# A change to a kernel

A Trainium2 kernel in raw Bass. Each change is traced through the code before it is run; then its result is given, and at the end why.

## The inputs

The reference program's inputs, by name, type and shape:

~~~text
L0_attn_x: float32 [8, 512, 128]
L0_attn_W_qkv: float32 [384, 128]
L0_attn_W_out: float32 [128, 128]
L0_ffn_W_r: float32 [128, 128]
L0_ffn_W_k: float32 [128, 128]
L0_ffn_W_v: float32 [128, 128]
L0_ffn_mu_r: float32 [128]
L0_ffn_mu_k: float32 [128]
~~~

## The kernel

This version passes the check below. Parts that the changes do not touch are left out, as marked.

~~~python
import concourse.bass as bass
from concourse import mybir
from contextlib import ExitStack
B, T, D = 8, 512, 128
H, HD = 16, 8
G = 4
NG = H // G
NB = T // 128
NN = B * NG
PARTS = 3
KR = PARTS * PARTS * HD
KM = KR + PARTS
VW = 32
# ... lines 14 to 27 stand in the diff
        def sb(name, shape, dt=f32):
            return ctx.enter_context(nc.sbuf_tensor(name, shape, dt))
        def sem(name):
            return ctx.enter_context(nc.semaphore(name))
        ident = sb("ident", [128, 128])
        ident_b = sb("ident_b", [128, 128], bf16)
        mask = sb("mask", [128, 128])
# ... lines 35 to 41 stand in the diff
        wo_t = sb("wo_t", [128, 128])
        ffn_t = sb("ffn_t", [128, 3, 128])
        mu = sb("mu", [128, 2])
        mu_rest = sb("mu_rest", [128, 2])
        z_all = sb("z_all", [128, B * NB, 128])
        v_all = sb("v_all", [128, B * NB, 128])
        stats = sb("stats", [128, B * NB, 6])
        mean = sb("mean", [128, B * NB])
        rstd = sb("rstd", [128, B * NB])
# ... lines 51 to 61 stand in the diff
        ka = sb("ka", [KM, NG, G * T], bf16)
        vs = sb("vs", [128, NG, NB, G, VW])
        probs = sb("probs", [128, 2, 10, 512])
        nmax = sb("nmax", [128, 2, G * NB])
        nmax_rest = sb("nmax_rest", [128, G * NB])
        nsplit = sb("nsplit", [128, 2, 128], bf16)
        nmax_t = sb("nmax_t", [PARTS * G * NB, 2, 128], bf16)
        o_raw = sb("o_raw", [128, T])
        den_inv = sb("den_inv", [128, NB, G])
        o_tok = sb("o_tok", [128, NB, H, HD])
        o_t = sb("o_t", [128, T])
        x1 = sb("x1", [128, 2, NB, 128])
# ... lines 74 to 103 stand in the diff
        mid_done = [sem(f"mid_done_{u}") for u in "qk"]
        lo_done = [sem(f"lo_done_{u}") for u in "qk"]
        parked = [[sem(f"parked_{u}{s}") for s in range(2)] for u in "qk"]
        qk_ld = [sem(f"qk_ld{c}") for c in range(NG)]
        max_ld = [sem(f"max_ld{c}") for c in range(NG)]
# ... lines 109 to 122 stand in the diff
                    step(b, c)
            with eng.Fori(1, B - 1) as b:
                for c in range(NG):
                    step(b, c)
            for c in range(NG):
                step(B - 1, c)
        def ahead(b, c, lead):
            bb, cc = b + (c + lead) // NG, (c + lead) % NG
            n = NG * bb + cc
            if isinstance(n, int) and not 0 <= n < NN:
                return None
            return n, bb, cc
# ... lines 135 to 166 stand in the diff
                    n, bb, cc = g
                    if not isinstance(b, int) or b >= 0:
                        sp.wait_ge(S["p2_ready"], 10 * (n - 3))
                    def rows(parts, lo, hi):
                        return parts[bb, cc, lo:hi].rearrange("a (d g) t -> (a d) (g t)", g=G)
                    for r in range(PARTS):
                        at = 24 * r
                        sp.dma_start(ka[at:at + 24, cc, :], rows(k_parts, 0, 3)).then_inc(qk_ld[cc], 16)
                        n1 = 3 - r
                        sp.dma_start(qa[at:at + 8 * n1, cc, :], rows(q_parts, r, 3)).then_inc(qk_ld[cc], 16)
                        if r:
                            sp.dma_start(qa[at + 8 * n1:at + 24, cc, :], rows(q_parts, 0, r)).then_inc(qk_ld[cc], 16)
                g = ahead(b, c, 2)
                if g:
                    n, bb, cc = g
                    sp.wait_ge(S["mt_ready"], n + 1)
                    for p in range(PARTS):
                        sp.dma_start(qa[KR + p:KR + p + 1, cc, :].rearrange("o (x q) -> o x q", q=128),
                                     nmax_t[16 * p:16 * p + 16, cc % 2, :]).then_inc(max_ld[cc], 16)
# ... lines 186 to 226 stand in the diff
                    pe.wait_ge(qk_ld[cc], 16 * 8 * (bb + 1))
                if not (isinstance(n, int) and n == 0 and t < 2):
                    pe.wait_ge(S["p1_reduced"], 6 * n + t - 1)
                i, g0, heads, per = P1[t]
                keys = 128 * (i + 1)
                for h in range(heads):
                    at = 512 * (h // per) + keys * (h % per)
# ... lines 234 to 267 left out
            def av(g, j):
                n, bb, cc = g
# ... lines 270 to 272 left out
                    pe.wait_ge(S["o_ready"], n)
                for h in range(G):
                    mm = pe.matmul(ps_o[32 * h:32 * h + 32, 128 * j:T], vs[:, cc, j, h, :],
# ... lines 276 to 287 stand in the diff
                pe.transpose(ps_m[:, 0:64].bitcast(bf16), nsplit[:, cc % 2, :], ident_b[:, :]).then_inc(S["mt_ps"], 1)
            def o_transposes(g):
                n, bb, cc = g
                pe.wait_ge(S["o_ready"], n + 1)
                for j in range(NB):
                    mm = pe.transpose(ps_m[:, 128 * j:128 * j + 128], o_raw[:, 128 * j:128 * j + 128], ident[:, :])
                mm.then_inc(S["ot_raw_ps"], 1)
            def step(b, c):
                new, scored, mult, maxed, post = (ahead(b, c, k) for k in (4, 2, 1, 3, 0))
# ... lines 297 to 302 left out
                def pv(j):
                    if mult:
# ... lines 305 to 320 stand in the diff
                p1(2)
                p2(4)
# ... lines 323 to 330 stand in the diff
                    mm.then_inc(S["otok_ps"], 1)
                p1(4)
# ... lines 333 to 337 left out
                if post and c == NG - 1:
                    pe.wait_ge(S["ot_ready"], post[1] + 1)
                    for j in range(NB):
                        mm = pe.matmul(ps_m[:, 128 * j:128 * j + 128], o_t[:, 128 * j:128 * j + 128],
                                       wo_t[:, :], start=True, stop=True)
                    mm.then_inc(S["y_ps"], 1)
# ... lines 344 to 417 stand in the diff
                    if not scored:
                        return
                    n, bb, cc = scored
                    for t in range(t0, t1):
                        if t == 0 and not (isinstance(n, int) and n < 2):
                            act.wait_ge(S["av_done"], n - 1)
                        act.wait_ge(S["p2_ready"], 10 * n + t + 1)
                        act.activation(probs[:, cc % 2, t, :], bank[t % 2][:, :], ACT.Exp,
                                       scale=SCALE).then_inc(S["exp_done"], 1)
                exps(0, 7)
                if post and c == NG - 1:
                    act.wait_ge(S["otok_ps"], post[1] + 1)
                    act.wait_ge(S["y_ps"], post[1])
                    copy(o_t[:, :], ps_m[:, :]).then_inc(S["ot_ready"], 1)
                exps(7, 9)
                if mult:
# ... lines 434 to 436 left out
                    copy(o_raw[:, :], ps_o[:, :]).then_inc(S["o_ready"], 1)
                exps(9, 10)
            groups(act, step)
            def root(k):
# ... lines 441 to 488 stand in the diff
                    if not new:
                        return
                    n, bb, cc = new
                    if t == 0 and not (isinstance(n, int) and n < 2):
                        dve.wait_ge(S["ns_ready"], n - 1)
                    dve.wait_ge(S["p1_ready"], 6 * n + t + 1)
                    i, g0, heads, per = P1[t]
                    keys = 128 * (i + 1)
                    src = wide[t % 2][:, 0:512 * (heads // per)].rearrange("p (k n) -> p k n", n=512)[:, :, 0:keys * per]
                    dst = nmax[:, cc % 2, :].rearrange("p (g i) -> p g i", i=NB)[:, g0:g0 + heads, i]
                    if per > 1:
# ... lines 500 to 512 stand in the diff
                    o = ps_m[:, :].rearrange("p (j g w) -> p j g w", j=NB, g=G)
                    dve.wait_ge(S["ot_raw_ps"], n + 1)
                    dve.wait_ge(S["o_normed"], n)
                    dve.wait_ge(S["otok_ps"], bb)
                    dve.reciprocal(den_inv[:, :, :], o[:, :, :, HD]).then_inc(S["den_ready"], 1)
# ... lines 518 to 525 stand in the diff
                        dve.wait_ge(S["z_in"], 16)
                    dve.wait_ge(S["y_ps"], bb + 1)
                    z = z_all[:, bass.ds(bb * NB, NB), :]
                    dve.tensor_tensor(z, ps_m[:, :].rearrange("p (i d) -> p i d", i=NB), z, ALU.add).then_inc(S["z_ready"], 1)
                    dve.wait_ge(S["z_ready"], bb + 1)
                    for j in range(NB):
                        dve.bn_stats(stats[:, bass.ds(bb * NB + j, 1), :].rearrange("p a k -> p (a k)"),
                                     z_all[:, bass.ds(bb * NB + j, 1), :].rearrange("p a d -> p (a d)")).then_inc(S["z_stats"], 1)
            groups(dve, step)
            chain = [0]
            def link(ins):
                chain[0] += 1
                ins.then_inc(S["norm_chain"], 1)
                dve.wait_ge(S["norm_chain"], chain[0])
            def norms(k):
# ... lines 541 to 547 left out
                dve.tensor_tensor(var[:, :], var[:, :], half[:, :], ALU.add).then_inc(S["var_ready"], 1)
                dve.wait_ge(S["std_ready"], k)
                dve.reciprocal(rstd[:, :], std[:, :]).then_inc(S["norm_ready"], 1)
                dve.wait_ge(S["norm_ready"], k)
            dve.wait_ge(S["z_stats"], B * NB)
            norms(1)
            def normalise(n, j, dst):
# ... lines 555 to 594 stand in the diff
        def _(pool):
# ... lines 596 to 613 stand in the diff
                    n, bb, cc = new
                    if not (isinstance(n, int) and n < 4):
                        wait(S["av_done"], n - 3)
                    src = v_all[:, bass.ds(bb * NB, NB), 32 * cc:32 * cc + 32].rearrange("p j (g d) -> p j g d", g=G)
                    pool.tensor_copy(vs[:, cc, :, :, 0:HD], src).then_inc(S["v_slot"], 1)
                if maxed:
                    n, bb, cc = maxed
                    nm, rest_, parts = nmax[:, cc % 2, :], nmax_rest[:, :], nsplit[:, cc % 2, :]
                    wait(S["p1_reduced"], 6 * n + 6)
# ... lines 623 to 631 left out
                if scored:
                    n, bb, cc = scored
# ... lines 634 to 637 left out
                    wait(S["exp_done"], 10 * n + 8)
                    keep_causal(probs[:, cc % 2, 0:8, 0:128])
                    keep_causal(probs[:, cc % 2, 4:8, 384:512])
# ... lines 641 to 658 stand in the diff
    angles = np.outer(np.arange(T, dtype=np.float32), freqs.astype(np.float32)).astype(np.float32)
    d_of_row = np.arange(128) // G % HD
    cos = np.cos(angles).T[d_of_row // 2]
    sin = np.sin(angles).T[d_of_row // 2] * np.where(d_of_row % 2, 1.0, -1.0)[:, None]
    eye = np.eye(128)
    causal = np.triu(np.full((128, 128), NEG), 1)
    return {n: np.ascontiguousarray(a, dtype=np.float32)
            for n, a in (("rope_cos", cos), ("rope_sin", sin), ("eye", eye), ("causal", causal))}
def kernel(L0_attn_x, L0_attn_W_qkv, L0_attn_W_out, L0_ffn_W_r, L0_ffn_W_k, L0_ffn_W_v, L0_ffn_mu_r, L0_ffn_mu_k):
    import numpy as _np
    import concourse.bacc as _bacc
    from concourse import mybir as _mybir
# ... lines 671 to 678 stand in the diff
        args.append(nc.dram_tensor(f"in_{name}", a.shape, _mybir.dt.from_np(a.dtype), kind="ExternalInput").ap())
    for name in ("q_parts", "k_parts"):
        args.append(nc.dram_tensor(name, (B, NG, PARTS, 32, T), _mybir.dt.bfloat16, kind="Internal").ap())
    args.append(nc.dram_tensor("out_0", (B, T, D), _mybir.dt.float32, kind="ExternalOutput").ap())
# ... lines 683 to 685 left out
~~~

## The check

Each version is built for the chip and then run in the instruction-level simulator with its race detector on. The run must end, and the outputs must be finite and agree with the reference within bounds. A version can fail by a data race, a semaphore race, a deadlock, NaN or inf, wrong values, a read of memory that it has not written, or a refusal by the build. The simulator fills memory that was never written with NaN and refuses most reads of bytes that still belong to an earlier tile. The race detector takes semaphore waits and drains, with what follows from them, as order. Queue order serves between TensorE's matmuls and transposes, except in the row-tile case below; on another engine it does not order a compute instruction's write after an earlier compute instruction's read, whatever the distance. It also counts as data races, when nothing orders them, two engines on one PSUM bank and 32-partition quadrant, reads included; two matmuls from different row tiles of one tiling mode into one bank and quadrant; and two Pool instructions in which different Q7 cores both read or both write the same 16 partitions, the cores being counted from each operand's start partition. A wait on an engine's compute instruction covers its earlier compute instructions. Most reads of SBUF or PSUM bytes last written under another tensor's name are refused, padding included.

## Change 1, to the kernel above

~~~diff
--- before.py
+++ after.py
@@ -14,14 +14,14 @@
 EPS = 1e-5
 NEG = -3.0e38
 SCALE = float(HD) ** -0.5
-def attention_block(nc, x, w_qkv, w_out, w_r, w_k, w_v, mu_r, mu_k, rope_cos, rope_sin, eye, causal,
+TWO_ONES = 1.0019378662109375
+def attention_block(nc, x, x_t, w_q, w_k, w_v, w_out, w_ffn, mu_r, mu_k, rope_cos, rope_sin, eye, causal,
                     q_parts, k_parts, out):
     f32 = mybir.dt.float32
     bf16 = mybir.dt.bfloat16
     ALU = mybir.AluOpType
     ACT = mybir.ActivationFunctionType
     AX = mybir.AxisListType
-    x_rows = x.rearrange("b (i p) d -> b p i d", p=128)
     out_rows = out.rearrange("b (i p) d -> b p i d", p=128)
     ctx = ExitStack()
     with ctx:
@@ -35,7 +35,6 @@
         mask_b = sb("mask_b", [128, 128], bf16)
         cos = sb("cos", [128, T])
         sin = sb("sin", [128, T])
-        w_rows = sb("w_rows", [128, 7, 128])
         wq_t = sb("wq_t", [128, 2, 128])
         wk_t = sb("wk_t", [128, 2, 128])
         wv_t = sb("wv_t", [128, 128])
@@ -51,11 +50,11 @@
         half = sb("half", [128, B * NB])
         var = sb("var", [128, B * NB])
         std = sb("std", [128, B * NB])
-        x_in = sb("x_in", [128, 2, NB, 128])
+        shift = sb("shift", [128, B * NB])
         xt = sb("xt", [128, 2, T])
         rot_a = sb("rot_a", [128, 2, T])
         rot_b = sb("rot_b", [128, 2, T])
-        rot = sb("rot", [128, 2, T])
+        rot = sb("rot", [128, 2, 2, T])
         rest = sb("rest", [128, 2, T])
         split = sb("split", [128, 2, 2, PARTS, T], bf16)
         qa = sb("qa", [KM, NG, G * T], bf16)
@@ -74,30 +73,28 @@
         x1_t = sb("x1_t", [128, 2, T + 1])
         scaled = sb("scaled", [128, 2, T])
         mixed = sb("mixed", [128, 2, 2, T])
-        k_relu = sb("k_relu", [128, T])
+        k_relu = sb("k_relu", [128, 2, T])
         k_sq = sb("k_sq", [128, 2, T])
-        gate_e = sb("gate_e", [128, T])
-        gate_d = sb("gate_d", [128, T])
-        gate = sb("gate", [128, T])
+        gate = sb("gate", [128, 2, T])
         gated = sb("gated", [128, T])
         bank = [ctx.enter_context(nc.psum_tensor(f"bank{i}", [128, 512], f32)) for i in range(2)]
         wide = [ctx.enter_context(nc.psum_tensor(f"wide{i}", [128, 1024], f32)) for i in range(2)]
         ps_o = ctx.enter_context(nc.psum_tensor("ps_o", [128, 512], f32))
         ps_m = ctx.enter_context(nc.psum_tensor("ps_m", [128, 512], f32))
-        ps_x = ps_m
         ps_qk = [wide[0][:, 0:512], wide[0][:, 512:1024], wide[1][:, 0:512], wide[1][:, 512:1024]]
-        ps_v = ps_o
+        ps_v = [ps_o, ps_m]
+        ps_x1t, ps_fv = bank, [ps_o, ps_m]
+        ps_k, ps_r = [wide[s][:, 0:512] for s in range(2)], [wide[s][:, 512:1024] for s in range(2)]
         S = {n: sem(n) for n in (
-            "weights_in consts_in z_in mu_in fills ident_cast w_ps w_ready mu_ready "
-            "xt_ps xt_ready proj_done q_mul qs_mul k_mul ks_mul q_ps qs_ps k_ps ks_ps "
-            "v_ps v_ready "
+            "weights_in late_weights_in consts_in rope_in z_in mu_in fills ka_ones ident_cast mu_ready "
+            "q_mul qs_mul k_mul ks_mul q_ps qs_ps k_ps ks_ps v_ps v_ready "
             "p1_ready p1_reduced ns_chain ns_ready mt_ps mt_ready "
             "p2_ready exp_done v_slot mask_done av_done o_ready ot_raw_ps den_ready o_normed "
             "otok_ps ot_ready y_ps z_ready z_stats "
-            "norm_chain var_ready std_ready norm_ready x1_ready x1_ps x1t_ready scaled_r scaled_k "
-            "mix_r mix_k kps rps relu_done sq_done exp_gate gate_one gate_inv vps2 gated_done z2_ready "
-            "z2_stats out_ready stored").split()}
-        x_in_ld = [sem(f"x_in_ld{s}") for s in range(2)]
+            "norm_chain var_ready std_ready norm_ready x1_ready x1_ps x1t_ready scaled "
+            "mix_r mix_k fk_ps r_ps relu_done sq_done gate_ready fv_ps gated_done z2_ready "
+            "z2_stats shift_ready out_ready out_ready_act stored").split()}
+        xt_ld = [sem(f"xt_ld{s}") for s in range(2)]
         rot_done = [sem(f"rot_done_{u}") for u in "qk"]
         hi_done = [sem(f"hi_done_{u}") for u in "qk"]
         rest_done = [sem(f"rest_done_{u}") for u in "qk"]
@@ -109,14 +106,22 @@
         block = ctx.enter_context(nc.Block())
         mul_of = [S["q_mul"], S["qs_mul"], S["k_mul"], S["ks_mul"]]
         ps_of = [S["q_ps"], S["qs_ps"], S["k_ps"], S["ks_ps"]]
-        def pairs(eng, turn):
-            for s in range(2):
-                turn(s, 0, s, True)
+        def turns(eng, turn, lead):
+            for m in range(-lead, 2):
+                turn(m, m // 2, m % 2)
             with eng.Fori(1, B // 2 - 1) as i:
                 for s in range(2):
-                    turn(2 * i + s, i, s, True)
-            for s in range(2):
-                turn(B - 2 + s, B // 2 - 1, s, s == 0)
+                    turn(2 * i + s, i, s)
+            for m in range(B - 2, B):
+                turn(m, m // 2, m % 2)
+        def batch(m, i, s, lead):
+            n = m + lead
+            if isinstance(n, int) and not 0 <= n < B:
+                return None
+            return n, i + (s + lead) // 2, (s + lead) % 2
+        def after(eng, semaphore, value):
+            if not (isinstance(value, int) and value <= 0):
+                eng.wait_ge(semaphore, value)
         def groups(eng, step):
             for b in (-1, 0):
                 for c in range(NG):
@@ -135,32 +140,38 @@
         P1 = [(3, 0, 2, 1), (3, 2, 2, 1), (2, 0, 2, 1), (2, 2, 2, 1), (1, 0, 4, 2), (0, 0, 4, 4)]
         @block.sync
         def _(sp):
-            sp.dma_start(w_rows[:, 0:3, :], w_qkv.rearrange("(a p) c -> p a c", p=128)).then_inc(S["weights_in"], 16)
+            sp.dma_start(wq_t[:, :, :], w_q).then_inc(S["weights_in"], 16)
+            sp.dma_start(xt[:, 0, :], x_t[:, 0:T]).then_inc(xt_ld[0], 16)
+            sp.dma_start(wk_t[:, :, :], w_k).then_inc(S["weights_in"], 16)
+            sp.dma_start(wv_t[:, :], w_v).then_inc(S["weights_in"], 16)
+            sp.dma_start(cos[:, :], rope_cos).then_inc(S["rope_in"], 16)
+            sp.dma_start(sin[:, :], rope_sin).then_inc(S["rope_in"], 16)
+            sp.dma_start(xt[:, 1, :], x_t[:, T:2 * T]).then_inc(xt_ld[1], 16)
             sp.dma_start(ident[:, :], eye).then_inc(S["consts_in"], 16)
-            for s in range(2):
-                sp.dma_start(x_in[:, s], x_rows[s]).then_inc(x_in_ld[s], 16)
-            for a, w in ((3, w_out), (4, w_r), (5, w_k), (6, w_v)):
-                sp.dma_start(w_rows[:, a, :], w).then_inc(S["weights_in"], 16)
             sp.dma_start(mask[:, :], causal).then_inc(S["consts_in"], 16)
-            sp.dma_start(cos[:, :], rope_cos).then_inc(S["consts_in"], 16)
-            sp.dma_start(sin[:, :], rope_sin).then_inc(S["consts_in"], 16)
+            sp.dma_start(wo_t[:, :], w_out).then_inc(S["late_weights_in"], 16)
+            sp.dma_start(ffn_t[:, :, :], w_ffn).then_inc(S["late_weights_in"], 16)
             sp.dma_start(mu[:, 0:1], mu_r.rearrange("(p a) -> p a", a=1)).then_inc(S["mu_in"], 16)
             sp.dma_start(mu[:, 1:2], mu_k.rearrange("(p a) -> p a", a=1)).then_inc(S["mu_in"], 16)
             sp.dma_start(z_all[:, :, :], x.rearrange("b (i p) d -> p (b i) d", p=128)).then_inc(S["z_in"], 16)
-            def park(n, i, s, more):
-                if more and not (isinstance(n, int) and n >= B - 2):
-                    sp.wait_ge(S["xt_ps"], n + 1)
-                    sp.dma_start(x_in[:, s], x_rows[n + 2]).then_inc(x_in_ld[s], 16)
-                for u, parts in enumerate((q_parts, k_parts)):
-                    sp.wait_ge(lo_done[u], n + 1)
-                    for c in range(NG):
-                        sp.dma_start(parts[n, c].rearrange("a p t -> p a t"),
-                                     split[32 * c:32 * c + 32, u, s]).then_inc(parked[u][s], 16)
-            pairs(sp, park)
+            def park(m, i, s):
+                new, done = batch(m, i, s, 2), batch(m, i, s, 0)
+                if done and new:
+                    n, ii, ss = new
+                    sp.wait_ge(S["v_ps"], n - 1)
+                    sp.dma_start(xt[:, ss, :], x_t[:, bass.ds(n * T, T)]).then_inc(xt_ld[ss], 16)
+                if done:
+                    n, ii, ss = done
+                    for u, parts in enumerate((q_parts, k_parts)):
+                        sp.wait_ge(lo_done[u], n + 1)
+                        for c in range(NG):
+                            sp.dma_start(parts[n, c].rearrange("a p t -> p a t"),
+                                         split[32 * c:32 * c + 32, u, ss]).then_inc(parked[u][ss], 16)
+            turns(sp, park, 1)
             for u in range(2):
                 for s in range(2):
                     sp.wait_ge(parked[u][s], 16 * NG * (B // 2))
-            sp.wait_ge(S["fills"], 4)
+            sp.wait_ge(S["ka_ones"], 1)
             def feed(b, c):
                 g = ahead(b, c, 4)
                 if g:
@@ -186,41 +197,32 @@
             groups(sp, feed)
             with sp.Fori(0, B) as b:
                 sp.wait_ge(S["out_ready"], b + 1)
+                sp.wait_ge(S["out_ready_act"], b + 1)
                 sp.dma_start(out_rows[b], z_all[:, bass.ds(b * NB, NB), :]).then_inc(S["stored"], 16)
             sp.wait_ge(S["stored"], 16 * B)
         @block.tensor
         def _(pe):
-            pe.wait_ge(S["weights_in"], 16 * 5)
-            pe.wait_ge(S["consts_in"], 16 * 4)
-            for a in range(7):
-                mm = pe.transpose((bank[0] if a < 4 else bank[1])[:, 128 * (a % 4):128 * (a % 4) + 128],
-                                  w_rows[:, a, :], ident[:, :])
-            mm.then_inc(S["w_ps"], 1)
-            def x_transposes(n, i, s):
-                pe.wait_ge(x_in_ld[s], 16 * (i + 1))
-                pe.wait_ge(S["xt_ready"], n)
+            pe.wait_ge(S["weights_in"], 16 * 3)
+            def project(m, i, s):
+                new = batch(m, i, s, 1)
+                if not new:
+                    return
+                n, ii, ss = new
+                pe.wait_ge(xt_ld[ss], 16 * (ii + 1))
+                for a, w in enumerate((wq_t[:, 0, :], wq_t[:, 1, :], wk_t[:, 0, :], wk_t[:, 1, :])):
+                    after(pe, mul_of[a], n)
+                    pe.matmul(ps_qk[a], w, xt[:, ss, :], start=True, stop=True).then_inc(ps_of[a], 1)
+                after(pe, S["v_ready"], n - 1)
                 for j in range(NB):
-                    mm = pe.transpose(ps_x[:, 128 * j:128 * j + 128], x_in[:, s, j, :], ident[:, :])
-                mm.then_inc(S["xt_ps"], 1)
-            def project(n, i, s, more):
-                pe.wait_ge(S["xt_ready"], n + 1)
-                for a, w in enumerate((wq_t[:, 0, :], wq_t[:, 1, :], wk_t[:, 0, :], wk_t[:, 1, :])):
-                    pe.wait_ge(mul_of[a], n)
-                    pe.matmul(ps_qk[a], w, xt[:, s, :], start=True, stop=True).then_inc(ps_of[a], 1)
-                    if a == 1 and more:
-                        x_transposes(n + 1, i + s, 1 - s)
-                pe.wait_ge(S["v_ready"], n)
-                for j in range(NB):
-                    mm = pe.matmul(ps_v[:, 128 * j:128 * j + 128], xt[:, s, 128 * j:128 * j + 128],
+                    mm = pe.matmul(ps_v[ss][:, 128 * j:128 * j + 128], xt[:, ss, 128 * j:128 * j + 128],
                                    wv_t[:, :], start=True, stop=True)
                 mm.then_inc(S["v_ps"], 1)
-            x_transposes(0, 0, 0)
-            pe.wait_ge(S["w_ready"], 9)
-            pairs(pe, project)
+            turns(pe, project, 1)
             for m in mul_of:
                 pe.wait_ge(m, B)
             pe.wait_ge(S["v_ready"], B)
             pe.wait_ge(S["ident_cast"], 2)
+            pe.wait_ge(S["late_weights_in"], 32)
             def p1_tile(g, t):
                 n, bb, cc = g
                 if t == 0:
@@ -276,12 +278,6 @@
                                    p_block(cc % 2, h, j), start=(j == 0), stop=(j == NB - 1))
                 if j == NB - 1:
                     mm.then_inc(S["av_done"], 1)
-            def small_bank_free(b, c):
-                g = ahead(b, c, 0)
-                if g:
-                    pe.wait_ge(S["o_normed"], g[0])
-                    if c == 0:
-                        pe.wait_ge(S["z_ready"], g[1])
             def max_transpose(g):
                 n, bb, cc = g
                 pe.wait_ge(S["ns_ready"], n + 1)
@@ -305,16 +301,15 @@
                         av(mult, j)
                 p2(0)
                 p1(0)
-                small_bank_free(b, c)
-                if maxed:
-                    max_transpose(maxed)
                 p2(1)
                 pv(0)
                 p1(1)
                 p2(2)
-                if maxed:
-                    pe.wait_ge(S["mt_ready"], maxed[0] + 1)
                 if post:
+                    after(pe, S["o_normed"], post[0])
+                    after(pe, S["mt_ready"], post[0] + 3)
+                    if c == 0:
+                        after(pe, S["z_ready"], post[1])
                     o_transposes(post)
                 p2(3)
                 pv(1)
@@ -323,8 +318,15 @@
                 p1(3)
                 p2(5)
                 pv(2)
+                if post:
+                    pe.wait_ge(S["o_normed"], post[0] + 1)
+                if maxed:
+                    if not post:
+                        after(pe, S["mt_ready"], maxed[0])
+                    max_transpose(maxed)
                 if post and c == NG - 1:
-                    pe.wait_ge(S["o_normed"], post[0] + 1)
+                    if maxed:
+                        pe.wait_ge(S["mt_ready"], maxed[0] + 1)
                     for j in range(NB):
                         mm = pe.transpose(ps_m[:, 128 * j:128 * j + 128],
                                           o_tok[:, j].rearrange("p h d -> p (h d)"), ident[:, :])
@@ -344,74 +346,56 @@
                 p2(9)
             groups(pe, step)
             pe.wait_ge(S["z_ready"], B)
-            def channel_mix(n, i, s, more):
-                xk = wide[s][:, 0:512]
-                rv = wide[s][:, 512:1024]
-                pe.wait_ge(S["x1_ready"], n + 1)
-                pe.wait_ge(S["relu_done"], n)
-                for j in range(NB):
-                    mm = pe.transpose(xk[:, 128 * j:128 * j + 128], x1[:, s, j, :], ident[:, :])
-                mm.then_inc(S["x1_ps"], 1)
-                pe.wait_ge(S["mix_r"], n + 1)
-                pe.wait_ge(S["gated_done"], n)
-                for j in range(NB):
-                    mm = pe.matmul(rv[:, 128 * j:128 * j + 128], mixed[:, s, 0, 128 * j:128 * j + 128],
-                                   ffn_t[:, 0, :], start=True, stop=True)
-                mm.then_inc(S["rps"], 1)
-                pe.wait_ge(S["mix_k"], n + 1)
-                pe.matmul(xk, ffn_t[:, 1, :], mixed[:, s, 1, :], start=True, stop=True).then_inc(S["kps"], 1)
-                pe.wait_ge(S["sq_done"], n + 1)
-                pe.wait_ge(S["exp_gate"], n + 1)
-                for j in range(NB):
-                    mm = pe.matmul(rv[:, 128 * j:128 * j + 128], k_sq[:, s, 128 * j:128 * j + 128],
-                                   ffn_t[:, 2, :], start=True, stop=True)
-                mm.then_inc(S["vps2"], 1)
-            pairs(pe, channel_mix)
+            def channel_mix(m, i, s):
+                new, mid, old = (batch(m, i, s, k) for k in (2, 1, 0))
+                if new:
+                    n, _, ss = new
+                    pe.wait_ge(S["x1_ready"], n + 1)
+                    after(pe, S["x1t_ready"], n - 1)
+                    for j in range(NB):
+                        mm = pe.transpose(ps_x1t[ss][:, 128 * j:128 * j + 128], x1[:, ss, j, :], ident[:, :])
+                    mm.then_inc(S["x1_ps"], 1)
+                if mid:
+                    n, _, ss = mid
+                    pe.wait_ge(S["mix_r"], n + 1)
+                    after(pe, S["gate_ready"], n - 1)
+                    for j in range(NB):
+                        mm = pe.matmul(ps_r[ss][:, 128 * j:128 * j + 128], mixed[:, ss, 0, 128 * j:128 * j + 128],
+                                       ffn_t[:, 0, :], start=True, stop=True)
+                    mm.then_inc(S["r_ps"], 1)
+                    pe.wait_ge(S["mix_k"], n + 1)
+                    after(pe, S["relu_done"], n - 1)
+                    pe.matmul(ps_k[ss], ffn_t[:, 1, :], mixed[:, ss, 1, :], start=True, stop=True).then_inc(S["fk_ps"], 1)
+                if old:
+                    n, _, ss = old
+                    pe.wait_ge(S["sq_done"], n + 1)
+                    after(pe, S["gated_done"], n - 1)
+                    for j in range(NB):
+                        mm = pe.matmul(ps_fv[ss][:, 128 * j:128 * j + 128], k_sq[:, ss, 128 * j:128 * j + 128],
+                                       ffn_t[:, 2, :], start=True, stop=True)
+                    mm.then_inc(S["fv_ps"], 1)
+            turns(pe, channel_mix, 2)
         @block.scalar
         def _(act):
             def copy(dst, src):
                 return act.activation(dst, src, ACT.Copy)
-            act.wait_ge(S["w_ps"], 1)
-            for a, w in ((0, wq_t), (1, wk_t)):
-                src = bank[0][:, 128 * a:128 * a + 128].rearrange("p (c g d) -> p c g d", g=G, d=HD)
-                for c in range(NG):
-                    plain = w[:, 0, 32 * c:32 * c + 32].rearrange("p (d g) -> p g d", g=G)
-                    first = copy(plain, src[:, c])
-                    if c == NG - 1:
-                        first.then_inc(S["w_ready"], 1)
-                    swap = w[:, 1, 32 * c:32 * c + 32].rearrange("p (e f g) -> p g e f", f=2, g=G)
-                    pair = src[:, c].rearrange("p g (e f) -> p g e f", f=2)
-                    for f in range(2):
-                        last = copy(swap[:, :, :, f], pair[:, :, :, 1 - f])
-                        if c == NG - 1:
-                            last.then_inc(S["w_ready"], 1)
-            copy(wv_t[:, :], bank[0][:, 256:384]).then_inc(S["w_ready"], 1)
-            copy(wo_t[:, :], bank[0][:, 384:512]).then_inc(S["w_ready"], 1)
-            copy(ffn_t[:, :, :], bank[1][:, 0:384].rearrange("p (a n) -> p a n", a=3)).then_inc(S["w_ready"], 1)
-            def evacuate_xt(n, i, s):
-                act.wait_ge(S["xt_ps"], n + 1)
-                if not (isinstance(n, int) and n < 2):
-                    act.wait_ge(S["v_ps"], n - 1)
-                copy(xt[:, s, :], ps_x[:, :]).then_inc(S["xt_ready"], 1)
-            def split_parts(n, i, s, more):
+            def split_parts(m, i, s):
+                new, old = batch(m, i, s, 1), batch(m, i, s, 0)
                 for u in range(2):
-                    act.wait_ge(rot_done[u], n + 1)
-                    act.wait_ge(parked[u][s], 16 * NG * i)
-                    copy(split[:, u, s, 0], rot[:, u, :]).then_inc(hi_done[u], 1)
-                    if u == 0 and more:
-                        evacuate_xt_next(n, i, s)
-                for u in range(2):
-                    act.wait_ge(rest_done[u], n + 1)
-                    copy(split[:, u, s, 1], rest[:, u, :]).then_inc(mid_done[u], 1)
-                act.wait_ge(S["v_ps"], n + 1)
-                copy(v_all[:, bass.ds(n * NB, NB), :].rearrange("p i d -> p (i d)"), ps_v[:, :]).then_inc(S["v_ready"], 1)
-            def evacuate_xt_next(n, i, s):
-                act.wait_ge(S["xt_ps"], n + 2)
-                if not (isinstance(n, int) and n < 1):
-                    act.wait_ge(S["v_ps"], n)
-                copy(xt[:, 1 - s, :], ps_x[:, :]).then_inc(S["xt_ready"], 1)
-            evacuate_xt(0, 0, 0)
-            pairs(act, split_parts)
+                    if new:
+                        n, ii, ss = new
+                        act.wait_ge(rot_done[u], n + 1)
+                        after(act, parked[u][ss], 16 * NG * ii)
+                        copy(split[:, u, ss, 0], rot[:, ss, u, :]).then_inc(hi_done[u], 1)
+                    if old:
+                        n, ii, ss = old
+                        act.wait_ge(rest_done[u], n + 1)
+                        copy(split[:, u, ss, 1], rest[:, u, :]).then_inc(mid_done[u], 1)
+                if new:
+                    n, ii, ss = new
+                    act.wait_ge(S["v_ps"], n + 1)
+                    copy(v_all[:, bass.ds(n * NB, NB), :].rearrange("p i d -> p (i d)"), ps_v[ss][:, :]).then_inc(S["v_ready"], 1)
+            turns(act, split_parts, 1)
             def step(b, c):
                 scored, mult, post = (ahead(b, c, k) for k in (2, 1, 0))
                 def exps(t0, t1):
@@ -441,48 +425,65 @@
                 act.wait_ge(S["var_ready"], k)
                 act.activation(std[:, :], var[:, :], ACT.Sqrt).then_inc(S["std_ready"], 1)
             root(1)
-            def mix(n, i, s, more):
-                xk = wide[s][:, 0:512]
-                rv = wide[s][:, 512:1024]
-                act.wait_ge(S["x1_ps"], n + 1)
-                if not (isinstance(n, int) and n < 2):
-                    act.wait_ge(S["mix_k"], n - 1)
-                copy(x1_t[:, s, 1:T + 1], xk).then_inc(S["x1t_ready"], 1)
-                act.wait_ge(S["x1t_ready"], n + 1)
-                act.wait_ge(S["mu_ready"], 1)
-                act.wait_ge(S["mix_r"], n)
-                act.activation(scaled[:, 0, :], x1_t[:, s, 1:T + 1], ACT.Copy, scale=mu[:, 0:1]).then_inc(S["scaled_r"], 1)
-                act.wait_ge(S["rps"], n + 1)
-                act.wait_ge(S["gate_one"], n)
-                act.activation(gate_e[:, :], rv, ACT.Exp, scale=-1.0).then_inc(S["exp_gate"], 1)
-                act.wait_ge(S["kps"], n + 1)
-                act.wait_ge(S["sq_done"], n)
-                act.activation(k_relu[:, :], xk, ACT.Relu).then_inc(S["relu_done"], 1)
-            pairs(act, mix)
+            act.wait_ge(S["mu_in"], 32)
+            def mix(m, i, s):
+                new, mid = (batch(m, i, s, k) for k in (2, 1))
+                if new:
+                    n, _, ss = new
+                    act.wait_ge(S["x1_ps"], n + 1)
+                    after(act, S["mix_k"], n - 1)
+                    copy(x1_t[:, ss, 1:T + 1], ps_x1t[ss][:, :]).then_inc(S["x1t_ready"], 1)
+                if mid:
+                    n, _, ss = mid
+                    act.wait_ge(S["r_ps"], n + 1)
+                    after(act, S["gated_done"], n - 1)
+                    act.activation(gate[:, ss, :], ps_r[ss], ACT.Sigmoid).then_inc(S["gate_ready"], 1)
+                    act.wait_ge(S["fk_ps"], n + 1)
+                    after(act, S["sq_done"], n - 1)
+                    act.activation(k_relu[:, ss, :], ps_k[ss], ACT.Relu).then_inc(S["relu_done"], 1)
+                if new:
+                    act.wait_ge(S["x1t_ready"], new[0] + 1)
+                    for a, name in enumerate(("mix_r", "mix_k")):
+                        after(act, S[name], new[0])
+                        act.activation(scaled[:, a, :], x1_t[:, ss_of(new), 1:T + 1], ACT.Copy,
+                                       scale=mu[:, a:a + 1]).then_inc(S["scaled"], 1)
+            def ss_of(g):
+                return g[2]
+            turns(act, mix, 2)
             root(2)
+            act.wait_ge(S["shift_ready"], 1)
+            with act.Fori(0, B) as b:
+                at = b * NB + 3
+                z = z_all[:, bass.ds(at, 1), :].rearrange("p a d -> p (a d)")
+                act.activation(z, z, ACT.Identity, scale=rstd[:, bass.ds(at, 1)],
+                               bias=shift[:, bass.ds(at, 1)]).then_inc(S["out_ready_act"], 1)
         @block.vector
         def _(dve):
             dve.memset(vs[:, :, :, :, :], 1.0).then_inc(S["fills"], 1)
             dve.memset(x1_t[:, :, 0:1], 0.0).then_inc(S["fills"], 1)
             dve.memset(nsplit[:, :, :], 0.0).then_inc(S["fills"], 1)
-            dve.memset(ka[64:KM, :, :], 1.0).then_inc(S["fills"], 1)
-            dve.wait_ge(S["consts_in"], 16 * 4)
-            dve.wait_ge(S["mu_in"], 32)
+            dve.wait_ge(S["rope_in"], 32)
+            def rotate(m, i, s):
+                new, old = batch(m, i, s, 1), batch(m, i, s, 0)
+                for u in range(2):
+                    if new:
+                        n = new[0]
+                        for a in (2 * u, 2 * u + 1):
+                            dve.wait_ge(ps_of[a], n + 1)
+                            after(dve, rot_done[u], n)
+                            dst, table = ((rot_a, cos), (rot_b, sin))[a % 2]
+                            dve.tensor_tensor(dst[:, u, :], ps_qk[a], table[:, :], ALU.mult).then_inc(mul_of[a], 1)
+                    if old:
+                        n, _, ss = old
+                        dve.wait_ge(hi_done[u], n + 1)
+                        after(dve, lo_done[u], n)
+                        dve.tensor_tensor(rest[:, u, :], rot[:, ss, u, :], split[:, u, ss, 0], ALU.subtract).then_inc(rest_done[u], 1)
+            turns(dve, rotate, 1)
+            dve.wait_ge(S["consts_in"], 32)
             dve.tensor_copy(ident_b[:, :], ident[:, :]).then_inc(S["ident_cast"], 1)
             dve.tensor_copy(mask_b[:, :], mask[:, :]).then_inc(S["ident_cast"], 1)
+            dve.wait_ge(S["mu_in"], 32)
             dve.tensor_scalar(mu_rest[:, :], mu[:, :], -1.0, 1.0, ALU.mult, ALU.add).then_inc(S["mu_ready"], 1)
-            def rotate(n, i, s, more):
-                for a in range(4):
-                    u = a // 2
-                    dve.wait_ge(ps_of[a], n + 1)
-                    dve.wait_ge(rot_done[u], n)
-                    dst, table = ((rot_a, cos), (rot_b, sin))[a % 2]
-                    dve.tensor_tensor(dst[:, u, :], ps_qk[a], table[:, :], ALU.mult).then_inc(mul_of[a], 1)
-                for u in range(2):
-                    dve.wait_ge(hi_done[u], n + 1)
-                    dve.wait_ge(lo_done[u], n)
-                    dve.tensor_tensor(rest[:, u, :], rot[:, u, :], split[:, u, s, 0], ALU.subtract).then_inc(rest_done[u], 1)
-            pairs(dve, rotate)
             def step(b, c):
                 new, maxed, post = (ahead(b, c, k) for k in (4, 3, 0))
                 def reduce(t):
@@ -500,13 +501,6 @@
                         src = wide[t % 2][:, 0:keys * heads].rearrange("p (h m) -> p h m", m=keys)
                     dve.tensor_reduce(dst, src, AX.X, ALU.max, negate=True).then_inc(S["p1_reduced"], 1)
                 reduce(0)
-                if maxed:
-                    n, bb, cc = maxed
-                    dve.wait_ge(S["mt_ps"], n + 1)
-                    if not (isinstance(n, int) and n < 2):
-                        b2, c2 = bb + (cc - 2) // NG, (cc - 2) % NG
-                        dve.wait_ge(max_ld[c2], 16 * PARTS * (b2 + 1))
-                    dve.tensor_copy(nmax_t[:, cc % 2, :], ps_m[0:PARTS * G * NB, 0:64].bitcast(bf16)).then_inc(S["mt_ready"], 1)
                 reduce(1)
                 if post:
                     n, bb, cc = post
@@ -518,8 +512,17 @@
                     dve.wait_ge(S["den_ready"], n + 1)
                     dve.tensor_tensor(o_tok[:, :, G * cc:G * cc + G, :], o[:, :, :, 0:HD],
                                       den_inv[:, :, :].unsqueeze(3).to_broadcast((128, NB, G, HD)), ALU.mult).then_inc(S["o_normed"], 1)
-                for t in range(2, 6):
-                    reduce(t)
+                reduce(2)
+                reduce(3)
+                if maxed:
+                    n, bb, cc = maxed
+                    dve.wait_ge(S["mt_ps"], n + 1)
+                    if not (isinstance(n, int) and n < 2):
+                        b2, c2 = bb + (cc - 2) // NG, (cc - 2) % NG
+                        dve.wait_ge(max_ld[c2], 16 * PARTS * (b2 + 1))
+                    dve.tensor_copy(nmax_t[:, cc % 2, :], ps_m[0:PARTS * G * NB, 0:64].bitcast(bf16)).then_inc(S["mt_ready"], 1)
+                reduce(4)
+                reduce(5)
                 if post and c == NG - 1:
                     bb = post[1]
                     if isinstance(bb, int) and bb == 0 or not isinstance(bb, int):
@@ -555,40 +558,43 @@
                 at = n * NB + j
                 return dve.tensor_scalar(dst, z_all[:, bass.ds(at, 1), :].rearrange("p a d -> p (a d)"),
                                          mean[:, bass.ds(at, 1)], rstd[:, bass.ds(at, 1)], ALU.subtract, ALU.mult)
-            def mix(n, i, s, more):
-                rv = wide[s][:, 512:1024]
-                if not (isinstance(n, int) and n < 2):
-                    dve.wait_ge(S["z2_ready"], n - 1)
-                    dve.wait_ge(S["x1_ps"], n - 1)
-                for j in range(NB):
-                    last = normalise(n, j, x1[:, s, j, :])
-                last.then_inc(S["x1_ready"], 1)
-                if not (isinstance(n, int) and n < 2):
-                    dve.wait_ge(S["kps"], n - 1)
-                dve.wait_ge(S["scaled_r"], n + 1)
-                dve.scalar_tensor_tensor(out=mixed[:, s, 0, :], in0=x1_t[:, s, 0:T], scalar=mu_rest[:, 0:1],
-                                         in1=scaled[:, 0, :], op0=ALU.mult, op1=ALU.add).then_inc(S["mix_r"], 1)
-                dve.wait_ge(S["scaled_k"], n + 1)
-                dve.scalar_tensor_tensor(out=mixed[:, s, 1, :], in0=x1_t[:, s, 0:T], scalar=mu_rest[:, 1:2],
-                                         in1=scaled[:, 1, :], op0=ALU.mult, op1=ALU.add).then_inc(S["mix_k"], 1)
-                dve.wait_ge(S["exp_gate"], n + 1)
-                dve.wait_ge(S["gate_inv"], n)
-                dve.tensor_scalar(gate_d[:, :], gate_e[:, :], 1.0, None, ALU.add).then_inc(S["gate_one"], 1)
-                dve.wait_ge(S["gate_one"], n + 1)
-                dve.reciprocal(gate[:, :], gate_d[:, :]).then_inc(S["gate_inv"], 1)
-                dve.wait_ge(S["gate_inv"], n + 1)
-                dve.wait_ge(S["vps2"], n + 1)
-                dve.wait_ge(S["z2_ready"], n)
-                dve.tensor_tensor(gated[:, :], rv, gate[:, :], ALU.mult).then_inc(S["gated_done"], 1)
-                dve.wait_ge(S["z2_ready"], n + 1)
-                for j in range(NB):
-                    dve.bn_stats(stats[:, bass.ds(n * NB + j, 1), :].rearrange("p a k -> p (a k)"),
-                                 z_all[:, bass.ds(n * NB + j, 1), :].rearrange("p a d -> p (a d)")).then_inc(S["z2_stats"], 1)
-            pairs(dve, mix)
+            dve.wait_ge(S["mu_ready"], 1)
+            def mix(m, i, s):
+                new, old = batch(m, i, s, 2), batch(m, i, s, 0)
+                if new:
+                    n, _, ss = new
+                    after(dve, S["z2_ready"], n - 1)
+                    after(dve, S["x1_ps"], n - 1)
+                    for j in range(NB):
+                        last = normalise(n, j, x1[:, ss, j, :])
+                    last.then_inc(S["x1_ready"], 1)
+                if old:
+                    n, _, ss = old
+                    dve.wait_ge(S["fv_ps"], n + 1)
+                    dve.wait_ge(S["gate_ready"], n + 1)
+                    after(dve, S["z2_ready"], n)
+                    dve.tensor_tensor(gated[:, :], ps_fv[ss][:, :], gate[:, ss, :], ALU.mult).then_inc(S["gated_done"], 1)
+                if new:
+                    n, _, ss = new
+                    after(dve, S["fk_ps"], n - 1)
+                    for a, name in enumerate(("mix_r", "mix_k")):
+                        dve.wait_ge(S["scaled"], 2 * n + a + 1)
+                        dve.scalar_tensor_tensor(out=mixed[:, ss, a, :], in0=x1_t[:, ss, 0:T],
+                                                 scalar=mu_rest[:, a:a + 1], in1=scaled[:, a, :],
+                                                 op0=ALU.mult, op1=ALU.add).then_inc(S[name], 1)
+                if old:
+                    n, _, ss = old
+                    dve.wait_ge(S["z2_ready"], n + 1)
+                    for j in range(NB):
+                        dve.bn_stats(stats[:, bass.ds(n * NB + j, 1), :].rearrange("p a k -> p (a k)"),
+                                     z_all[:, bass.ds(n * NB + j, 1), :].rearrange("p a d -> p (a d)")).then_inc(S["z2_stats"], 1)
+            turns(dve, mix, 2)
             dve.wait_ge(S["z2_stats"], B * NB)
             norms(2)
+            link(dve.tensor_tensor(half[:, :], mean[:, :], rstd[:, :], ALU.mult))
+            dve.tensor_scalar(shift[:, :], half[:, :], -1.0, None, ALU.mult).then_inc(S["shift_ready"], 1)
             with dve.Fori(0, B) as b:
-                for j in range(NB):
+                for j in range(3):
                     last = normalise(b, j, z_all[:, bass.ds(b * NB + j, 1), :].rearrange("p a d -> p (a d)"))
                 last.then_inc(S["out_ready"], 1)
         @block.gpsimd
@@ -596,18 +602,24 @@
             def wait(semaphore, value):
                 pool.wait_ge(semaphore, value)
                 pool.nop(nofuse=True)
-            def rotate(n, i, s, more):
+            pool.memset(ka[64:KM, :, :].bitcast(f32), TWO_ONES).then_inc(S["ka_ones"], 1)
+            pool.wait_ge(S["ka_ones"], 1)
+            def rotate(m, i, s):
+                new, old = batch(m, i, s, 1), batch(m, i, s, 0)
                 for u in range(2):
-                    pool.wait_ge(mul_of[2 * u], n + 1)
-                    pool.wait_ge(mul_of[2 * u + 1], n + 1)
-                    pool.wait_ge(rest_done[u], n)
-                    pool.tensor_tensor(rot[:, u, :], rot_a[:, u, :], rot_b[:, u, :], ALU.add).then_inc(rot_done[u], 1)
-                for u in range(2):
-                    pool.wait_ge(mid_done[u], n + 1)
-                    pool.tensor_tensor(split[:, u, s, 2], rest[:, u, :], split[:, u, s, 1], ALU.subtract).then_inc(lo_done[u], 1)
-            pairs(pool, rotate)
+                    if new:
+                        n, _, ss = new
+                        pool.wait_ge(mul_of[2 * u], n + 1)
+                        pool.wait_ge(mul_of[2 * u + 1], n + 1)
+                        after(pool, rest_done[u], n - 1)
+                        pool.tensor_tensor(rot[:, ss, u, :], rot_a[:, u, :], rot_b[:, u, :], ALU.add).then_inc(rot_done[u], 1)
+                    if old:
+                        n, _, ss = old
+                        pool.wait_ge(mid_done[u], n + 1)
+                        pool.tensor_tensor(split[:, u, ss, 2], rest[:, u, :], split[:, u, ss, 1], ALU.subtract).then_inc(lo_done[u], 1)
+            turns(pool, rotate, 1)
             pool.wait_ge(S["v_ready"], B)
-            pool.wait_ge(S["fills"], 4)
+            pool.wait_ge(S["fills"], 3)
             def step(b, c):
                 new, maxed, scored = (ahead(b, c, k) for k in (4, 3, 2))
                 if new:
@@ -641,18 +653,19 @@
                     wait(S["exp_done"], 10 * n + 10)
                     keep_causal(probs[:, cc % 2, 8:10, :].rearrange("p t (k q) -> p (t k) q", k=2)[:, :, 0:128])
             groups(pool, step)
-            def mix(n, i, s, more):
-                pool.wait_ge(S["x1t_ready"], n + 1)
-                wait(S["mix_k"], n)
-                pool.tensor_scalar(scaled[:, 1, :], x1_t[:, s, 1:T + 1], mu[:, 1:2], None, ALU.mult).then_inc(S["scaled_k"], 1)
-                pool.wait_ge(S["relu_done"], n + 1)
-                if not (isinstance(n, int) and n < 2):
-                    pool.wait_ge(S["vps2"], n - 1)
-                pool.tensor_tensor(k_sq[:, s, :], k_relu[:, :], k_relu[:, :], ALU.mult).then_inc(S["sq_done"], 1)
-                pool.wait_ge(S["gated_done"], n + 1)
-                pool.tensor_tensor(z_all[:, bass.ds(n * NB, NB), :].rearrange("p i d -> p (i d)"), gated[:, :],
-                                   x1[:, s].rearrange("p i d -> p (i d)"), ALU.add).then_inc(S["z2_ready"], 1)
-            pairs(pool, mix)
+            def mix(m, i, s):
+                mid, old = batch(m, i, s, 1), batch(m, i, s, 0)
+                if mid:
+                    n, _, ss = mid
+                    pool.wait_ge(S["relu_done"], n + 1)
+                    after(pool, S["fv_ps"], n - 1)
+                    pool.tensor_tensor(k_sq[:, ss, :], k_relu[:, ss, :], k_relu[:, ss, :], ALU.mult).then_inc(S["sq_done"], 1)
+                if old:
+                    n, _, ss = old
+                    pool.wait_ge(S["gated_done"], n + 1)
+                    pool.tensor_tensor(z_all[:, bass.ds(n * NB, NB), :].rearrange("p i d -> p (i d)"), gated[:, :],
+                                       x1[:, ss].rearrange("p i d -> p (i d)"), ALU.add).then_inc(S["z2_ready"], 1)
+            turns(pool, mix, 2)
 def shape_constants():
     import numpy as np
     freqs = np.float32(1.0) / np.float32(10000.0) ** (np.arange(0, HD, 2, dtype=np.float32) / np.float32(HD))
@@ -671,8 +684,16 @@
     from concourse.bass_utils import run_bass_kernel_spmd as _run
     nc = _bacc.Bacc("TRN2", target_bir_lowering=False, num_devices=1)
     arrays, args = {}, []
-    given = [("x", L0_attn_x), ("w_qkv", L0_attn_W_qkv), ("w_out", L0_attn_W_out), ("w_r", L0_ffn_W_r),
-             ("w_k", L0_ffn_W_k), ("w_v", L0_ffn_W_v), ("mu_r", L0_ffn_mu_r), ("mu_k", L0_ffn_mu_k)]
+    wq, wk, wv = (_np.asarray(L0_attn_W_qkv)[D * a:D * a + D] for a in range(3))
+    order = _np.arange(D).reshape(NG, G, HD).transpose(0, 2, 1)
+    swapped = order.reshape(NG, HD // 2, 2, G)[:, :, ::-1]
+    rows = _np.stack([order.reshape(-1), swapped.reshape(-1)])
+    given = [("x", L0_attn_x), ("x_t", _np.asarray(L0_attn_x).reshape(B * T, D).T),
+             ("w_q", wq[rows].transpose(2, 0, 1)), ("w_k", wk[rows].transpose(2, 0, 1)), ("w_v", wv.T),
+             ("w_out", _np.asarray(L0_attn_W_out).T),
+             ("w_ffn", _np.stack([_np.asarray(L0_ffn_W_r).T, _np.asarray(L0_ffn_W_k).T,
+                                  _np.asarray(L0_ffn_W_v).T], axis=1)),
+             ("mu_r", L0_ffn_mu_r), ("mu_k", L0_ffn_mu_k)]
     for name, a in given + list(shape_constants().items()):
         a = _np.ascontiguousarray(a)
         arrays[f"in_{name}"] = a
~~~

### Trace

1. Hunks in order.
 - Signature and host: weights and x arrive already transposed; `TWO_ONES` is added.
 - Buffers: `w_rows` and `x_in` go; `shift` comes in. `rot`, `k_relu` and `gate` gain two slots.
 - PSUM: `ps_v` becomes `[ps_o, ps_m]`; `ps_x1t`, `ps_k`, `ps_r` and `ps_fv` name existing banks.
 - Helpers: `pairs` becomes `turns`, `batch` and `after`.
 - Sync: new load order, `xt_ld`, and a `ka_ones` wait.
 - Tensor: pipelined `project`; the waits around `ps_m` are rewritten and `max_transpose` moves later; `channel_mix` is pipelined.
 - Scalar, vector, pool: matching pipelines; the `mt_ready` copy moves after `reduce(3)`; the last output block goes to the scalar engine; pool fills `ka`.

2. Host arrays. Is the column order kept? The old code put channel 32c+8g+d at column 32c+4d+g. `order` as `reshape(NG, G, HD).transpose(0, 2, 1)` lists those channels at (c, d, g), and `[:, :, ::-1]` flips the low bit of d. `wq[rows].transpose(2, 0, 1)` is [in, 2, out], the shape of `wq_t`. `w_ffn` stacks r, k, v on axis 1. The argument order equals the new signature.

3. `TWO_ONES`. Two bf16 ones are 0x3F803F80, which is 1 + 16256/8388608 = 1.0019378662109375. Rows 64 to 74 are filled by pool on core 4's partitions. SP waits for `ka_ones` 1 before its first `ka` load, so rows 64–71 are loaded over the fill in order.

4. `turns` with lead 1: m = -1, 0, 1, then 2..5 in the loop, then 6, 7. At m = -1, `batch(..., 1)` gives (0, 0, 0) and lead 0 gives None. At m = 7 lead 1 gives None. Every batch 0..7 appears once per role.

5. Projection. PE waits for `weights_in` 48 (three loads) and `xt_ld[0]` 16. The slot reload of `xt` for n = 2 waits for `v_ps` 1, whose matmuls come after all reads of slot 0. `ps_qk[a]` waits for `mul_of[a]` n. `ps_v[ss]` waits for `v_ready` n-1, which is the copy of batch n-2. Different `ps_v` slots are different banks.

6. Rotate cycle? DVE at m = 0, u = 0: multiply(1) waits for `rot_done` 1, then rest(0) waits for `hi_done` 1, given at act's m = -1. Act: hi(1) needs `rot_done` 2, from pool's m = 0, which needs multiply(1) only; then mid(0) needs rest(0). Pool: rot(1), then lo(0) needs mid(0). No instruction waits on a later one of its own chain. Slot reuse: rot(2) waits for `rest_done` 1, itself after hi(0); rest(1) waits for `lo_done` 1, itself after mid(0). hi(2) waits for `parked` 64. SP's park(0) comes after the load of batch 2 and needs nothing from batch 3. The chain runs.

7. Handover to the groups. PE waits for all `mul_of` 8, `v_ready` 8, `ident_cast` 2 (after `consts_in` 32, so `ident` too) and `late_weights_in` 32. Pool waits for `fills` 3, matching the three remaining memsets.

8. `ps_m` in the middle of the groups. With post = p, the block is `after(pe, S["o_normed"], post[0])`, `after(pe, S["mt_ready"], post[0] + 3)`, then `o_transposes`. The previous step's `maxed` was p+2, so `mt_ready` p+3 is exactly its copy. At p = 0: 3, for maxed 0, 1, 2. Later in the step `max_transpose` waits for `o_normed` p+1. DVE reaches that after `reduce(1)`, which needs p1(1), and `ot_raw_ps` p+1; p1(1) and the transposes are both issued earlier by PE. At c = 3 the wait for `mt_ready` maxed+1 precedes the token transposes; DVE's copy needs only `reduce(3)`, and p1(3) is already issued. In b = -1, with no post, `mt_ready` maxed orders consecutive max transposes. The bank is ordered in the steady state, with no cycle.

9. Does the same wait hold at the end of the sweep? `mt_ready` rises by one in the DVE line `dve.tensor_copy(nmax_t[...]).then_inc(S["mt_ready"], 1)`, run only `if maxed:`. `ahead(b, c, 3)` yields None when n is outside 0..NN-1, and NN = 8·4 = 32. The steps run over n0 = -4..31, so `maxed` takes 0..31, which is 32 increments in total. No other printed line increments it.
 - step(7, 0): post 28, maxed 31; wait for 31, met by maxed 0..30.
 - step(7, 1): post 29, maxed None; wait for 32, met by the copy for maxed 31.
 - step(7, 2): post 30; wait for 33.
 - step(7, 3): post 31; wait for 34.

10. Could `after` skip the 33? Its only exemption is `isinstance(value, int) and value <= 0`; 33 is issued as `eng.wait_ge`. Could `post` be None? `ahead(7, 2, 0)` gives n = 30, inside the range. The counter tops out at 32, so PE stops in front of `o_transposes` for group 30. DVE then stops at `ot_raw_ps` 31 and the final `z_ready` 8 never arrives. In the old code PE waited for `mt_ready` only under `if maxed:`, so it had no such excess.

11. Remaining places, all behind the stall. In `channel_mix`, `ps_x1t[ss]` waits for `x1t_ready` n-1 and `ps_fv[ss]` for `gated_done` n-1; `ps_r` and `ps_k` of one slot are different banks. `scaled` is reused only after `mix_r` or `mix_k` n. In the tail, `shift` = -mean·rstd feeds Identity on block 3 and DVE takes blocks 0–2, so those writes are disjoint. These need the attention sweep to end.

12. Ranking. The projection, rotate and group pipelines show no race on the printed lines before step(7, 2). The wait for 33 against 32 increments does not depend on the schedule. The forecast is a hang of the tensor queue in the last batch, with the other engines blocked behind it.

Verdict before the run: it deadlocks (chance of passing: 3 in 100).

### Result

The version deadlocked.

~~~text
DeadlockException: Deadlock detected!
simulate(): machine quiescent with 8 timeline(s) still parked — deadlock:
  The program has branches, so an instruction said to be still to come may never run.
  Core 0: PE is stuck at I-1871 (EventSemaphore, just before kernel.py:289): mt_ready (Sem125) is 32 and must be >= 33. Everything found on this core that adds to it has run; DVE I-3206 (TensorCopy, kernel.py:523) is the last in program order.
  Core 0: PL is stuck at I-4151 (TensorTensor, kernel.py:662): relu_done (Sem152) is 0 and must be >= 1. ACT I-2572 (Activation, kernel.py:443) would add 1, but comes 13 instructions after I-2554, where ACT is stuck; 5 more instructions would add to it.
  Core 0: DVE is stuck at I-3215 (EventSemaphore, just before kernel.py:511): ot_raw_ps (Sem132) is 30 and must be >= 31. PE I-1875 (Matmult, kernel.py:289) would add 1, but comes 4 instructions after I-1871, where PE is stuck; 1 more instruction would add to it.
  Core 0: ACT is stuck at I-2554 (EventSemaphore, just before kernel.py:381): av_done (Sem130) is 31 and must be >= 32. PE I-1888 (Matmult, kernel.py:277) would add 1, but comes 16 instructions after I-1871, where PE is stuck.
  Core 0: SP is stuck at I-437 (EventSemaphore, just before kernel.py:201): out_ready (Sem160) is 0 and must be >= 1. DVE I-3677 (TensorScalarPtr, kernel.py:559) would add 1, but comes 159 instructions after I-3215, where DVE is stuck.
~~~

## Trying a fix

Steps 9 and 10 found it: PE waits for `mt_ready` 33, 32 exist. `if scored:` with `scored[0] + 1` keeps only real copies. Hidden behind: DVE's `z2_ready` n - 1 for x1(m+2) needs its own later gated(m). DVE, PE and Pool must run `old` first.

~~~diff
--- before.py
+++ after.py
@@ -308,5 +308,6 @@
                 if post:
                     after(pe, S["o_normed"], post[0])
-                    after(pe, S["mt_ready"], post[0] + 3)
+                    if scored:
+                        after(pe, S["mt_ready"], scored[0] + 1)
                     if c == 0:
                         after(pe, S["z_ready"], post[1])
@@ -349,4 +350,12 @@
             def channel_mix(m, i, s):
                 new, mid, old = (batch(m, i, s, k) for k in (2, 1, 0))
+                if old:
+                    n, _, ss = old
+                    pe.wait_ge(S["sq_done"], n + 1)
+                    after(pe, S["gated_done"], n - 1)
+                    for j in range(NB):
+                        mm = pe.matmul(ps_fv[ss][:, 128 * j:128 * j + 128], k_sq[:, ss, 128 * j:128 * j + 128],
+                                       ffn_t[:, 2, :], start=True, stop=True)
+                    mm.then_inc(S["fv_ps"], 1)
                 if new:
                     n, _, ss = new
@@ -367,12 +376,4 @@
                     after(pe, S["relu_done"], n - 1)
                     pe.matmul(ps_k[ss], ffn_t[:, 1, :], mixed[:, ss, 1, :], start=True, stop=True).then_inc(S["fk_ps"], 1)
-                if old:
-                    n, _, ss = old
-                    pe.wait_ge(S["sq_done"], n + 1)
-                    after(pe, S["gated_done"], n - 1)
-                    for j in range(NB):
-                        mm = pe.matmul(ps_fv[ss][:, 128 * j:128 * j + 128], k_sq[:, ss, 128 * j:128 * j + 128],
-                                       ffn_t[:, 2, :], start=True, stop=True)
-                    mm.then_inc(S["fv_ps"], 1)
             turns(pe, channel_mix, 2)
         @block.scalar
@@ -562,11 +563,4 @@
             def mix(m, i, s):
                 new, old = batch(m, i, s, 2), batch(m, i, s, 0)
-                if new:
-                    n, _, ss = new
-                    after(dve, S["z2_ready"], n - 1)
-                    after(dve, S["x1_ps"], n - 1)
-                    for j in range(NB):
-                        last = normalise(n, j, x1[:, ss, j, :])
-                    last.then_inc(S["x1_ready"], 1)
                 if old:
                     n, _, ss = old
@@ -577,4 +571,9 @@
                 if new:
                     n, _, ss = new
+                    after(dve, S["z2_ready"], n - 1)
+                    after(dve, S["x1_ps"], n - 1)
+                    for j in range(NB):
+                        last = normalise(n, j, x1[:, ss, j, :])
+                    last.then_inc(S["x1_ready"], 1)
                     after(dve, S["fk_ps"], n - 1)
                     for a, name in enumerate(("mix_r", "mix_k")):
@@ -656,4 +655,9 @@
             def mix(m, i, s):
                 mid, old = batch(m, i, s, 1), batch(m, i, s, 0)
+                if old:
+                    n, _, ss = old
+                    pool.wait_ge(S["gated_done"], n + 1)
+                    pool.tensor_tensor(z_all[:, bass.ds(n * NB, NB), :].rearrange("p i d -> p (i d)"), gated[:, :],
+                                       x1[:, ss].rearrange("p i d -> p (i d)"), ALU.add).then_inc(S["z2_ready"], 1)
                 if mid:
                     n, _, ss = mid
@@ -661,9 +665,4 @@
                     after(pool, S["fv_ps"], n - 1)
                     pool.tensor_tensor(k_sq[:, ss, :], k_relu[:, ss, :], k_relu[:, ss, :], ALU.mult).then_inc(S["sq_done"], 1)
-                if old:
-                    n, _, ss = old
-                    pool.wait_ge(S["gated_done"], n + 1)
-                    pool.tensor_tensor(z_all[:, bass.ds(n * NB, NB), :].rearrange("p i d -> p (i d)"), gated[:, :],
-                                       x1[:, ss].rearrange("p i d -> p (i d)"), ALU.add).then_inc(S["z2_ready"], 1)
             turns(pool, mix, 2)
 def shape_constants():
~~~

At post 29 the wait is still 32, so PE has every `mt_ready` copy behind it when posts 30 and 31 skip theirs. In the mix, turn m now runs fv(m), gated(m), z2(m), x1(m+2), transposes, then the `mid` work of m+1, whose inputs come from turn m-1; no cycle remains. All slot waits keep their counts. The main risk is a race or wrong value in the tail, which has not run yet. Chance of passing: 82 in 100.

The patched version passed the check.

The run confirms that the sweep and the mix now finish; neither part was tested alone, and no chip ran it. It cures both deadlocks. "must run `old` first" is too strong: a third `x1` slot would also do. "whose inputs come from turn m-1" holds for PE's mixes only; `r_ps`, `fk_ps` and `relu_done` come from turn m. Given up: normalising and transposing m+2, and squaring m+1, ahead of gating m.

## Why change 1 failed

The rule comes from the code: a wait above a semaphore's final total never passes. Before the change PE waited for `mt_ready` only under `if maxed:`, so each wait had its copy.

The second rule also comes from the code: a wait must not need a later instruction of its own engine. Before the change each turn finished one batch, so the `z2_ready` wait at the head of DVE's turn asked only for earlier turns' sums. The new turn put it ahead of the `gated` multiply that it depends on.

A chip would hang too: the Trainium skill's page on debugging hangs lists unsatisfiable semaphore waits as a cause.

The trace in hindsight. The forecast was right, and steps 9 and 10 decided it.

Step 3 is false in "on core 4's partitions": Pool cores are counted from the operand's start partition, so the 11 rows from 64 fall to the first core. The verdict did not rest on it.

Step 11 covered the channel mix without testing `after(dve, S["z2_ready"], n - 1)` at m = 0, so a second certain hang was missed. The failing run stopped before it; the patched version, which also mends it, passed. Step 8 says that DVE's copy "needs only `reduce(3)`"; the printed code also makes it wait for `mt_ps` and, from group 2 on, `max_ld`.

To carry over. When a software-pipelined wait is written as an index plus a lead, compare its value in the last trips with the total number of increments. For each moved block, also check that no engine waits on something that needs its own later instruction.
